# Expert feed-forward loop re-cut: first-layer pieces and second-layer tiles interleaved from one shared schedule on the tensor, scalar and vector engines

A Trainium2 kernel in raw Bass, reviewed for correctness before it was run.

## The reference

~~~python
import numpy as np
import jax
import jax.numpy as jnp
def _softmax(x, axis=-1):
    return jax.nn.softmax(x, axis=axis)
def _gelu(x):
    return jax.nn.gelu(x, approximate=True)
def _silu(x):
    return jax.nn.silu(x)
def _sigmoid(x):
    return jax.nn.sigmoid(x)
def _layernorm(x, axis=-1, eps=1e-05):
    m = jnp.mean(x, axis=axis, keepdims=True)
    v = jnp.var(x, axis=axis, keepdims=True)
    return (x - m) / jnp.sqrt(v + eps)
def _scatter_add(tgt, idx, src, axis=0):
    return tgt.at[idx].add(src)
def _segment_sum(src, seg, n):
    return jax.ops.segment_sum(src, seg, n)
kernel_name = 'mk_lm_tower_d1_tok_ids1024_r4_ae537c'
def setup_inputs(seed: int=0):
    np.random.seed(seed)
    _w = jnp.asarray
    def _rec_inputs():
        import jax
        import jax.numpy as jnp
        _rk = jax.random.key(seed)
        x = jax.random.randint(jax.random.fold_in(_rk, 1), (2, 2048), 0, 64, jnp.int32)
        return x
    x = _rec_inputs()
    def _L0_tok_setup():
        import jax, jax.numpy as jnp
        import numpy as np
        N_FFT = 64
        HOP = 64
        NUM_FREQ = N_FFT // 2 + 1
        def _stft_mag(sig, window):
            L = sig.shape[1]
            pad = N_FFT // 2
            x = jnp.pad(sig, ((0, 0), (pad, pad)), mode='reflect')
            n_frames = 1 + L // HOP
            idx = jnp.arange(n_frames)[:, None] * HOP + jnp.arange(N_FFT)[None, :]
            frames = x[:, idx] * window
            spec = jnp.fft.rfft(frames, axis=-1)
            r, im = (spec.real, spec.imag)
            m2 = r * r + im * im
            mag = jnp.where(m2 == 0, 0.0, jnp.sqrt(jnp.where(m2 == 0, 1.0, m2)))
            return (mag, n_frames)
        def _linear_interp_last(feat, out_len):
            in_len = feat.shape[-1]
            coord = jnp.clip((jnp.arange(out_len) + 0.5) * (in_len / out_len) - 0.5, 0.0, in_len - 1.0)
            i0 = jnp.floor(coord).astype(jnp.int32)
            i1 = jnp.minimum(i0 + 1, in_len - 1)
            w = (coord - i0).astype(feat.dtype)
            return feat[..., i0] * (1.0 - w) + feat[..., i1] * w
        key = jax.random.key(seed)
        k0, k1, k2 = jax.random.split(key, 3)
        B, L, V, d_model = (2, 256, 64, 256)
        d_emb = int(d_model * 0.7)
        d_stft = d_model - d_emb
        input_ids = jax.random.randint(k0, (B, L), 0, V)
        emb_table = jax.random.normal(k1, (V, d_emb), jnp.float32) * 0.02
        proj_w = jax.random.normal(k2, (d_stft, V * NUM_FREQ), jnp.float32) * 0.02
        proj_b = jnp.zeros((d_stft,), jnp.float32)
        n = jnp.arange(N_FFT, dtype=jnp.float32)
        window = 0.5 * (1.0 - jnp.cos(2.0 * jnp.pi * n / N_FFT))
        return {'input_ids': input_ids, 'emb_table': emb_table, 'proj_w': proj_w, 'proj_b': proj_b, 'window': window}
    _L0_tok_all = _L0_tok_setup()
    _L0_tok_in = {k: v for k, v in _L0_tok_all.items() if k in ('emb_table', 'proj_w', 'proj_b', 'window')}
    del _L0_tok_all
    def _L0_attn_setup():
        import jax, jax.numpy as jnp
        import numpy as np
        H = 256
        W_CTX = 2
        def _local_attention(x, Wq, bq, Wk, bk, Wv, bv):
            B, S, Hd = x.shape
            Q = x @ Wq + bq
            K = x @ Wk + bk
            V = x @ Wv + bv
            w = W_CTX
            win = 2 * w + 1
            idx = jnp.arange(S)[:, None] + jnp.arange(-w, w + 1)[None, :]
            valid = (idx >= 0) & (idx < S)
            idx_c = jnp.clip(idx, 0, S - 1)
            Kw = K[:, idx_c]
            Vw = V[:, idx_c]
            scores = jnp.einsum('bsh,bswh->bsw', Q, Kw) / jnp.sqrt(jnp.float32(Hd))
            scores = jnp.where(valid[None], scores, -jnp.inf)
            probs = jax.nn.softmax(scores, axis=-1)
            return jnp.einsum('bsw,bswh->bsh', probs, Vw)
        key = jax.random.key(seed)
        ks = jax.random.split(key, 7)
        B, S = (4, 512)
        sd = 1.0 / np.sqrt(H)
        inp = {'sequence_output': jax.random.normal(ks[0], (B, S, H), dtype=jnp.float32), 'Wq': jax.random.uniform(ks[1], (H, H), jnp.float32, -sd, sd), 'bq': jax.random.uniform(ks[2], (H,), jnp.float32, -sd, sd), 'Wk': jax.random.uniform(ks[3], (H, H), jnp.float32, -sd, sd), 'bk': jax.random.uniform(ks[4], (H,), jnp.float32, -sd, sd), 'Wv': jax.random.uniform(ks[5], (H, H), jnp.float32, -sd, sd), 'bv': jax.random.uniform(ks[6], (H,), jnp.float32, -sd, sd)}
        return inp
    _L0_attn_all = _L0_attn_setup()
    _L0_attn_in = {k: v for k, v in _L0_attn_all.items() if k in ('Wq', 'bq', 'Wk', 'bk', 'Wv', 'bv')}
    del _L0_attn_all
    def _L0_ffn_setup():
        import math
        import jax, jax.numpy as jnp
        import numpy as np
        E = 8
        K = 2
        CF = 1.25
        D = 256
        F = 512
        B, S = (4, 512)
        key = jax.random.key(seed)
        ks = jax.random.split(key, 8)
        sd = 1.0 / math.sqrt(D)
        sf = 1.0 / math.sqrt(F)
        return {'x': jax.random.normal(ks[0], (B, S, D), jnp.float32), 'router_w': jax.random.normal(ks[1], (D, E), jnp.float32) * sd, 'router_b': jnp.zeros((E,), jnp.float32), 'w1': jax.random.normal(ks[2], (E, D, F), jnp.float32) * sd, 'b1': jax.random.normal(ks[3], (E, F), jnp.float32) * 0.01, 'w2': jax.random.normal(ks[4], (E, F, D), jnp.float32) * sf, 'b2': jax.random.normal(ks[5], (E, D), jnp.float32) * 0.01}
    _L0_ffn_all = _L0_ffn_setup()
    _L0_ffn_in = {k: v for k, v in _L0_ffn_all.items() if k in ('router_w', 'router_b', 'w1', 'b1', 'w2', 'b2')}
    del _L0_ffn_all
    return {'x': x, 'L0_tok_emb_table': _L0_tok_in['emb_table'], 'L0_tok_proj_w': _L0_tok_in['proj_w'], 'L0_tok_proj_b': _L0_tok_in['proj_b'], 'L0_tok_window': _L0_tok_in['window'], 'L0_attn_Wq': _L0_attn_in['Wq'], 'L0_attn_bq': _L0_attn_in['bq'], 'L0_attn_Wk': _L0_attn_in['Wk'], 'L0_attn_bk': _L0_attn_in['bk'], 'L0_attn_Wv': _L0_attn_in['Wv'], 'L0_attn_bv': _L0_attn_in['bv'], 'L0_ffn_router_w': _L0_ffn_in['router_w'], 'L0_ffn_router_b': _L0_ffn_in['router_b'], 'L0_ffn_w1': _L0_ffn_in['w1'], 'L0_ffn_b1': _L0_ffn_in['b1'], 'L0_ffn_w2': _L0_ffn_in['w2'], 'L0_ffn_b2': _L0_ffn_in['b2']}
def reference(x, L0_tok_emb_table, L0_tok_proj_w, L0_tok_proj_b, L0_tok_window, L0_attn_Wq, L0_attn_bq, L0_attn_Wk, L0_attn_bk, L0_attn_Wv, L0_attn_bv, L0_ffn_router_w, L0_ffn_router_b, L0_ffn_w1, L0_ffn_b1, L0_ffn_w2, L0_ffn_b2):
    import jax
    import jax.numpy as jnp
    def _L0_tok_ref(input_ids, emb_table, proj_w, proj_b, window):
        import jax, jax.numpy as jnp
        import numpy as np
        N_FFT = 64
        HOP = 64
        NUM_FREQ = N_FFT // 2 + 1
        def _stft_mag(sig, window):
            L = sig.shape[1]
            pad = N_FFT // 2
            x = jnp.pad(sig, ((0, 0), (pad, pad)), mode='reflect')
            n_frames = 1 + L // HOP
            idx = jnp.arange(n_frames)[:, None] * HOP + jnp.arange(N_FFT)[None, :]
            frames = x[:, idx] * window
            spec = jnp.fft.rfft(frames, axis=-1)
            r, im = (spec.real, spec.imag)
            m2 = r * r + im * im
            mag = jnp.where(m2 == 0, 0.0, jnp.sqrt(jnp.where(m2 == 0, 1.0, m2)))
            return (mag, n_frames)
        def _linear_interp_last(feat, out_len):
            in_len = feat.shape[-1]
            coord = jnp.clip((jnp.arange(out_len) + 0.5) * (in_len / out_len) - 0.5, 0.0, in_len - 1.0)
            i0 = jnp.floor(coord).astype(jnp.int32)
            i1 = jnp.minimum(i0 + 1, in_len - 1)
            w = (coord - i0).astype(feat.dtype)
            return feat[..., i0] * (1.0 - w) + feat[..., i1] * w
        B, L = input_ids.shape
        V = emb_table.shape[0]
        word_embeds = emb_table[input_ids]
        sig = jax.nn.one_hot(input_ids, V, dtype=jnp.float32)
        sig = jnp.transpose(sig, (0, 2, 1)).reshape(B * V, L)
        mag, T = _stft_mag(sig, window)
        feat = mag.reshape(B, V, T, NUM_FREQ).transpose(0, 3, 1, 2)
        feat = feat.reshape(B, NUM_FREQ * V, T)
        up = _linear_interp_last(feat, L)
        stft_feat = jnp.transpose(up, (0, 2, 1))
        stft_enc = stft_feat @ proj_w.T + proj_b
        return jnp.concatenate([word_embeds, stft_enc], axis=-1)
    def _L0_attn_ref(sequence_output, Wq, bq, Wk, bk, Wv, bv):
        import jax, jax.numpy as jnp
        import numpy as np
        H = 256
        W_CTX = 2
        def _local_attention(x, Wq, bq, Wk, bk, Wv, bv):
            B, S, Hd = x.shape
            Q = x @ Wq + bq
            K = x @ Wk + bk
            V = x @ Wv + bv
            w = W_CTX
            win = 2 * w + 1
            idx = jnp.arange(S)[:, None] + jnp.arange(-w, w + 1)[None, :]
            valid = (idx >= 0) & (idx < S)
            idx_c = jnp.clip(idx, 0, S - 1)
            Kw = K[:, idx_c]
            Vw = V[:, idx_c]
            scores = jnp.einsum('bsh,bswh->bsw', Q, Kw) / jnp.sqrt(jnp.float32(Hd))
            scores = jnp.where(valid[None], scores, -jnp.inf)
            probs = jax.nn.softmax(scores, axis=-1)
            return jnp.einsum('bsw,bswh->bsh', probs, Vw)
        return _local_attention(sequence_output, Wq, bq, Wk, bk, Wv, bv)
    def _L0_ffn_ref(x, router_w, router_b, w1, b1, w2, b2):
        import math
        import jax, jax.numpy as jnp
        import numpy as np
        E = 8
        K = 2
        CF = 1.25
        D = 256
        F = 512
        B, S = (4, 512)
        b, s, d = x.shape
        xf = x.reshape(-1, d)
        T = b * s
        A = T * K
        cap = max(1, int(math.ceil(CF * A / E)))
        logits = xf @ router_w + router_b
        probs = jax.nn.softmax(logits, axis=-1)
        topk_p, topk_i = jax.lax.top_k(probs, K)
        topk_p = topk_p / jnp.clip(topk_p.sum(-1, keepdims=True), 1e-09)
        a_tok = jnp.repeat(jnp.arange(T), K)
        a_exp = topk_i.reshape(-1)
        a_w = topk_p.reshape(-1)
        order = jnp.argsort(a_exp)
        se, st, sw = (a_exp[order], a_tok[order], a_w[order])
        counts = jnp.bincount(se, length=E)
        starts = jnp.cumsum(counts) - counts
        rank = jnp.arange(A) - starts[se]
        keep = rank < cap
        slot = jnp.where(keep, se * cap + rank, E * cap)
        buf = jnp.zeros((E * cap + 1, d), x.dtype).at[slot].set(xf[st])
        buf = buf[:-1].reshape(E, cap, d)
        h = jax.nn.gelu(jnp.einsum('ecd,edf->ecf', buf, w1) + b1[:, None, :], approximate=False)
        eo = jnp.einsum('ecf,efd->ecd', h, w2) + b2[:, None, :]
        eo_flat = jnp.concatenate([eo.reshape(E * cap, d), jnp.zeros((1, d), x.dtype)], axis=0)
        w = jnp.where(keep, sw, 0.0)[:, None]
        out = jnp.zeros_like(xf).at[st].add(eo_flat[slot] * w)
        return out.reshape(b, s, d)
    h = _L0_tok_ref(x, L0_tok_emb_table, L0_tok_proj_w, L0_tok_proj_b, L0_tok_window)
    h = h + _L0_attn_ref(_layernorm(h, axis=-1), L0_attn_Wq, L0_attn_bq, L0_attn_Wk, L0_attn_bk, L0_attn_Wv, L0_attn_bv)
    h = h + _L0_ffn_ref(_layernorm(h, axis=-1), L0_ffn_router_w, L0_ffn_router_b, L0_ffn_w1, L0_ffn_b1, L0_ffn_w2, L0_ffn_b2)
    return h
_drawn_inputs = setup_inputs
def setup_inputs(seed=0):
    import zlib
    import numpy as np
    out = dict(_drawn_inputs(seed))
    spreads = {'L0_tok_proj_b': (0.0, 0.1), 'L0_ffn_router_b': (0.0, 0.1)}
    factors = {'L0_attn_Wq': 8.0,
     'L0_attn_bq': 38.272,
     'L0_attn_Wk': 8.0,
     'L0_attn_bk': 64.0,
     'L0_ffn_b1': 8.0,
     'L0_ffn_b2': 7.482}
    for name, (base, spread) in spreads.items():
        noise = np.random.default_rng([zlib.crc32(name.encode()), seed]).standard_normal(out[name].shape)
        drawn = base * np.exp(spread * noise) if base else spread * noise
        out[name] = jnp.asarray(drawn.astype(out[name].dtype))
    for name, factor in factors.items():
        out[name] = (out[name] * factor).astype(out[name].dtype)
    return out
~~~

## The kernel before

This version passed the check below.

Parts that the change does not touch are left out, as marked.

~~~python
from contextlib import ExitStack
import numpy as np
import concourse.bass as bass
from concourse import mybir
ALU = mybir.AluOpType
ACT = mybir.ActivationFunctionType
AX = mybir.AxisListType
F32 = mybir.dt.float32
F16 = mybir.dt.float16
BF16 = mybir.dt.bfloat16
I32 = mybir.dt.int32
P = 128
B, L = 2, 2048
TOK = B * L
V, NF, FR = 64, 33, 33
H, DE = 256, 179
DS = H - DE
NFP = 17
KZ = V + FR + 1
GRP, NG = 512, TOK // 512
NT = TOK // P
TPG = GRP // P
WCTX = 2
WIN = GRP + 2 * WCTX
KEYS = P + 2 * WCTX
EVEN = KZ - 2
HW = WIN // 2
OW = H + 8 + 1
E, FF = 8, 512
CAP = 1280
ST = CAP // P
HS = ST // 2
HALF = HS * P
CH = HALF // 2
FT = FF // P
STAGES = 10
EXTRA = 384
XB = 3
GB = 4
HALVES = 2 * E
RING = 16
ROW = H + 16
META = E + 1
FAR = 32768.0
CHUNKS = ((0, 2), (2, 2), (4, 2), (6, 1), (7, 1))
EPS = 1e-5
DFT_SCALE = 256.0
X_SCALE = 16.0
W_SCALE = 256.0
FRAMES_PER_BANK = 512 // (2 * NFP)
C_DFT = 0
C_IOTA = C_DFT + 4 * NFP
C_PART = C_IOTA + P
C_ID = C_PART + 1
C_TRI = C_ID + P
C_SUM = C_TRI + P
C_ROW97 = C_SUM + (NG // 2) ** 2
C_TOK = C_ROW97 + KZ
C_PREF = C_TOK + NT
C_BASE = C_PREF + E
C_LIM = C_BASE + E
C_DUMP = C_LIM + E
C_PAD = C_DUMP + 2 * NT
NCONST = C_PAD + ST
def wait(eng, sem, value):
    if isinstance(value, int) and value <= 0:
        return
    eng.wait_ge(sem, value)
def build(nc, ids_frames, ids_win, window, emb, proj_w, proj_b, wq, wk, wv, bqk, bv, wr, br,
          w1, b1, w2, b2, consts, frames_of, masks, out):
    with ExitStack() as ctx:
        def sb(name, shape, dt=F32):
            return ctx.enter_context(nc.sbuf_tensor(name, shape, dt))
        def sem(name):
            return ctx.enter_context(nc.semaphore(name))
# ... lines 76 to 196 left out
        bank = [ctx.enter_context(nc.psum_tensor(f"bank{i}", [P, 512], F32)) for i in range(8)]
        bank_s = [bank[0], bank[1]]
        ranks = bank[5][:, 0:8 * E]
        slot_rows = nc.dram_tensor("slot_rows", [E * CAP + 2 * TOK, ROW], F32, kind="Internal").ap()
        slot_x = slot_rows.bitcast(F16)
        inv_dram = nc.dram_tensor("inv_rows", [NG, WIN], F32, kind="Internal").ap()
# ... lines 203 to 229 left out
            "hout_ready", "scaled", "pair_hi", "stage_free"))
        var_chain, r_ready, x_hi, x_lo, rows_sent, fill_ready, filled = (sem(n) for n in (
            "var_chain", "r_ready", "x_hi", "x_lo", "rows_sent", "fill_ready", "filled"))
        rt_chain, logits_ready, exps_ready, counts_ready, ranks_done, ranks_read, slots_ready = (sem(n) for n in (
            "rt_chain", "logits_ready", "exps_ready", "counts_ready", "ranks_done", "ranks_read", "slots_ready"))
        l1_done, gelu_done, hi_ready, lo_ready = (sem(n) for n in (
            "l1_done", "gelu_done", "hi_ready", "lo_ready"))
        y_done, y_scaled, y_ready, b2_ready, misc_ready = (sem(n) for n in (
            "y_done", "y_scaled", "y_ready", "b2_ready", "misc_ready"))
        sent_low = [sem(f"sent_low{c}") for c in range(len(CHUNKS))]
        sent_high = [sem(f"sent_high{c}") for c in range(len(CHUNKS))]
        landed = [sem(f"landed{j}") for j in range(XB)]
        hout_sent = [sem(f"hout_sent{j}") for j in range(2)]
        scattered = [sem(f"scattered{j}") for j in range(2)]
        iota_f = con[:, C_IOTA:C_IOTA + P]
        part_f = con[:, C_PART:C_PART + 1]
        ident = con[:, C_ID:C_ID + P]
        def chunk_tiles(c):
            first, n = CHUNKS[c]
            return range(TPG * first, TPG * (first + n))
        def ended(g):
            return [c for c, (first, n) in enumerate(CHUNKS) if first + n - 1 == g]
        def chunk_of(n):
            return next(c for c in range(len(CHUNKS)) if n in chunk_tiles(c))
        w1_v = w1.rearrange("e (k p) f -> p e k f", p=P)
        w2_v = w2.rearrange("e (k p) f -> p e k f", p=P)
        def load_stage(eng, n):
            src, k = ((w1_v, 2), (w2_v, FT))[n % 2]
            eng.dma_start(stage[n].rearrange("p (k c) -> p k c", k=k), src[:, n // 2, :, :]
                          ).then_inc(ld_stage[n % STAGES], 16)
        block = ctx.enter_context(nc.Block())
        chunks = [(c, min(FRAMES_PER_BANK, B * FR - c)) for c in range(0, B * FR, FRAMES_PER_BANK)]
        dft_bank = [bank[4], bank[5], bank[6], bank[7], bank[0]]
        @block.sync
        def _(sp):
            sp.dma_start(ids_f, ids_frames).then_inc(ld_ids, 16)
            sp.dma_start(win_s[:, :], window).then_inc(ld_ids, 16)
            sp.dma_start(con[:, 0:C_PART], consts[:, 0:C_PART]).then_inc(ld_con_first, 16)
            sp.dma_start(ids, ids_win.partition_broadcast(V)).then_inc(ld_win, 16)
            sp.dma_start(con[:, C_PART:NCONST], consts[:, C_PART:NCONST]).then_inc(ld_con, 16)
            sp.wait_ge(t_zero, 1)
            for b in range(B):
                sp.dma_start(ta[0:V, b, 0:DE], emb).then_inc(ld_emb, 16)
            sp.dma_start(pw, proj_w).then_inc(ld_pw, 16)
            sp.dma_start(pbs[V:V + FR, :], proj_b.partition_broadcast(FR)).then_inc(ld_pw, 16)
            sp.dma_start(zall[V:V + 32, :, :], frames_of[0:32]).then_inc(ld_zc, 16)
            sp.dma_start(zall[V + 32:KZ, :, :], frames_of[32:FR + 1]).then_inc(ld_zc, 16)
            for dst, src in ((wq_s, wq), (wk_s, wk), (wv_s, wv), (wr_s[:, :, :], wr)):
                sp.dma_start(dst, src.rearrange("(k p) n -> p k n", p=P)).then_inc(ld_proj, 16)
            sp.dma_start(bqk_s[:, :, :], bqk).then_inc(ld_proj, 16)
            sp.dma_start(bv_s, bv).then_inc(ld_proj, 16)
            sp.dma_start(br_s[:, :], br.partition_broadcast(P)).then_inc(ld_proj, 16)
            sp.dma_start(b1s[:, :, :], b1).then_inc(ld_bias, 16)
            load_stage(sp, 0)
            load_stage(sp, 1)
# ... lines 285 to 297 left out
            def spread_inverse(g):
                wait(sp, u_ready, 2 * (g - 1))
                wait(sp, inv_landed, 32 * g)
                src = inv_dram[g:g + 1, :]
                sp.dma_start(inv_std[0:EVEN, g % 2, :], src.partition_broadcast(EVEN)).then_inc(inv_landed, 16)
# ... lines 303 to 317 left out
            for j in range(2):
                sp.wait_ge(hout_sent[j], 8 * NG)
            sp.dma_start(b2s, b2.partition_broadcast(P)).then_inc(ld_b2, 16)
            for c in range(len(CHUNKS)):
                sp.wait_ge(sent_low[c], 16 * len(chunk_tiles(c)))
            for k in range(HALVES):
                if k == 2:
                    for c in range(len(CHUNKS)):
                        sp.wait_ge(sent_high[c], 16 * len(chunk_tiles(c)))
                wait(sp, l1_done, 8 * (k - XB + 1))
                sp.dma_start_transpose(out=xT[:, k % XB, :, :],
                                       in_=slot_x[k * HALF:(k + 1) * HALF, 0:2 * H]).then_inc(landed[k % XB], 16)
                sp.dma_start(meta[:, k, :, :],
                             slot_rows.bitcast(I32)[k * HALF:(k + 1) * HALF, H:H + META].rearrange(
                                 "(s p) c -> p s c", p=P)).then_inc(landed[k % XB], 16)
        @block.gpsimd
        def _(pool):
            nc.gpsimd.memset(ta[:, :, :], 0.0).then_inc(t_zero, 1)
            nc.gpsimd.memset(tb[:, :, :], 0.0).then_inc(t_zero, 1)
            nc.gpsimd.memset(sixteen[:, :], X_SCALE).then_inc(t_zero, 1)
            def pair_low(n):
                dst = (w1s, w2s)[n % 2]
                pool.wait_ge(pair_hi, n + 1)
                nc.gpsimd.tensor_tensor(dst[:, 1, n // 2, :, :].rearrange("p k c -> p (k c)"), stage[n],
                                        dst[:, 0, n // 2, :, :].rearrange("p k c -> p (k c)"),
                                        ALU.subtract).then_inc(stage_free, 1)
            for n in range(2 * E):
                pair_low(n)
            pool.wait_ge(filled, 16 * (E + 1))
            def send_rows(c, side, tiles=None):
                pool.wait_ge(slots_ready, c + 1)
                for n in tiles or chunk_tiles(c):
                    pool.wait_ge(x_lo, n + 1)
                    nc.gpsimd.indirect_dma_start(
                        out=slot_rows,
                        out_offset=bass.IndirectOffsetOnAxis(ap=slots[:, side, n:n + 1], axis=0),
                        in_=x2w[:, n % RING, :], in_offset=None).then_inc((sent_low, sent_high)[side][c], 16)
            for c in (0, 1):
                send_rows(c, 0)
# ... lines 357 to 365 left out
            for k in range(HALVES):
                pool.wait_ge(landed[k % XB], 32 * (k // XB + 1))
                for j in range(2):
                    wait(pool, scattered[j], 80 * (k // 2))
                for s in range(HS):
                    pool.wait_ge(y_ready, HS * k + s + 1)
                    nc.gpsimd.indirect_dma_start(
                        out=out.rearrange("t p c -> (t p) c"),
                        out_offset=bass.IndirectOffsetOnAxis(ap=meta[:, k, s, 0:1], axis=0),
                        in_=y[:, k % 2, s, :], in_offset=None, compute_op=ALU.add).then_inc(scattered[k % 2], 16)
            for j in range(2):
                pool.wait_ge(scattered[j], 80 * E)
        @block.scalar
        def _(act):
# ... lines 380 to 397 left out
            nc.scalar.activation(mall[:, :, :].rearrange("p b k -> p (b k)"), bank[5][0:KZ, 0:B * KZ],
                                 ACT.Copy).then_inc(m_ready, 1)
            pair_high(2)
            act.wait_ge(q_done, 1)
            nc.scalar.activation(qT[:, :, :, :].rearrange("p j b k -> p (j b k)"), bank[6][:, 0:2 * B * KZ],
                                 ACT.Copy).then_inc(qk_copied, 1)
            act.wait_ge(k_done, 1)
            nc.scalar.activation(kT[:, :, :, :].rearrange("p j b k -> p (j b k)"), bank[7][:, 0:2 * B * KZ],
                                 ACT.Copy).then_inc(qk_copied, 1)
            pair_high(3)
            pair_high(4)
            act.wait_ge(b_done, 1)
            nc.scalar.activation(ball[:, :, :].rearrange("p b k -> p (b k)"), bank[4][0:KZ, 0:B * KZ],
                                 ACT.Copy, scale=H ** -0.5).then_inc(b_ready, 1)
            for half in range(2):
                for n in (range(5, 8), range(8, 12))[half]:
                    pair_high(n)
                act.wait_ge(zm_used, NG // 2 * (half + 1))
                wait(act, rinv_ready, half)
                for hf in range(2):
                    nc.scalar.activation(sd[:, hf, :], bank[2 + hf][0:NG // 2, 0:HW], ACT.Sqrt, scale=1.0 / H,
                                         bias=epsr[0:NG // 2, 0:1]).then_inc(sd_ready, 1)
            act.wait_ge(fill_ready, 2)
            for e in range(E):
# ... lines 422 to 425 left out
            def copy_g(g):
                act.wait_ge(g_done, g + 1)
                wait(act, s_done, g)
                nc.scalar.activation(gT, bank[4][0:KZ, :], ACT.Copy).then_inc(g_ready, 1)
            def copy_ut(g):
                act.wait_ge(ut_done, g + 1)
                wait(act, mix_done, g)
                nc.scalar.activation(ut[:, 0:TPG, :].rearrange("p t k -> p (t k)"), bank[5][:, 0:TPG * KZ],
                                     ACT.Copy).then_inc(ut_ready, 1)
                nc.scalar.activation(ut[0:2 * WCTX, TPG, :], bank[5][0:2 * WCTX, TPG * KZ:(TPG + 1) * KZ],
                                     ACT.Copy).then_inc(ut_ready, 1)
            def exps(g, t):
                if t == 0:
                    act.wait_ge(nmax_ready, g + 1)
                    wait(act, pt_done, g)
                nc.scalar.activation(pr[:, t, :], sm[:, t, :], ACT.Exp, bias=nmx[:, t:t + 1],
                                     accum_out=psum_row[:, t:t + 1]).then_inc(exp_done, 1)
            def copy_prT(g):
                act.wait_ge(pt_done, g + 1)
                wait(act, mix_done, g)
                nc.scalar.activation(prT, bank[3][:, :], ACT.Copy).then_inc(prT_ready, 1)
                nc.scalar.activation(prE.rearrange("p t q -> p (t q)"), bank[7][0:2 * WCTX, EXTRA:EXTRA + TPG * 32],
                                     ACT.Copy).then_inc(prT_ready, 1)
            def rows_high(c, tiles):
                act.wait_ge(r_ready, c + 1)
                act.wait_ge(filled, 16 * (E + 1))
                for n in tiles:
# ... lines 453 to 456 left out
                    nc.scalar.activation(x2[:, n % RING, 0:H], hc[:, n, 0:H], ACT.Copy,
                                         scale=r16[:, n:n + 1]).then_inc(x_hi, 1)
            def residual_rows(g):
                wait(act, hout_sent[g % 2], 16 * (g // 2))
                for t in range(TPG):
                    n = TPG * g + t
                    act.wait_ge(hc_ready, n + 1)
                    nc.scalar.activation(hout[:, g % 2, t, :], hc[:, n, 0:H], ACT.Identity,
                                         bias=hc[:, n, OW - 1:OW]).then_inc(hout_ready, 1)
            def route_exps(c):
                n = len(chunk_tiles(c))
                act.wait_ge(logits_ready, c + 1)
                nc.scalar.activation(ex[:, 0:n, :], lg[:, 0:n, :], ACT.Exp).then_inc(exps_ready, 1)
            def attend(g):
                more, more2 = g + 1 < NG, g + 2 < NG
                act.wait_ge(mix_done, g + 1)
                wait(act, o_done, TPG * g)
                nc.scalar.activation(yT, bank[2][0:KZ, :], ACT.Copy).then_inc(mix_ready, 1)
                if more:
                    copy_ut(g + 1)
# ... lines 477 to 480 left out
                for t, then_exps in enumerate(((0, 1), (2, 3), (), ())):
                    n = TPG * g + t
                    act.wait_ge(o_done, n + 1)
                    nc.scalar.activation(hc[:, n, :], bank[6 + t % 2][:, 0:OW], ACT.Copy).then_inc(hc_ready, 1)
                    if more:
                        for to in then_exps:
# ... lines 487 to 490 left out
                    copy_g(g + 2)
                for c in ended(g - 2):
                    tiles = chunk_tiles(c)
                    if len(tiles) > TPG:
                        rows_high(c, tiles[6:])
                for c in ended(g - 1):
                    tiles = chunk_tiles(c)
                    rows_high(c, tiles if len(tiles) == TPG else tiles[:6])
                residual_rows(g)
            copy_g(0)
            pair_high(12)
            copy_ut(0)
            for t in range(TPG):
                exps(0, t)
            pair_high(13)
            copy_prT(0)
            copy_g(1)
            pair_high(14)
            pair_high(15)
            for g in range(NG):
                attend(g)
            last = len(CHUNKS) - 1
            route_exps(last)
            rows_high(last, chunk_tiles(last))
            def gelus(k):
                e = k // 2
                for f in range(FT):
                    for c in range(2):
                        n = 8 * k + 2 * f + c
                        act.wait_ge(l1_done, n + 1)
                        wait(act, lo_ready, n - GB + 1)
                        nc.scalar.activation(gel[:, n % GB, :], bank[n % 4][:, 0:CH], ACT.Gelu,
                                             bias=b1s[:, e, f:f + 1],
                                             scale=1.0 / (X_SCALE * W_SCALE)).then_inc(gelu_done, 1)
            def weighted(k):
                e = k // 2
                act.wait_ge(landed[k % XB], 32 * (k // XB + 1))
                wait(act, scattered[k % 2], 80 * e)
                for s in range(HS):
                    n = HS * k + s
                    act.wait_ge(y_done, n + 1)
                    nc.scalar.activation(y[:, k % 2, s, :], bank[4 + n % 4][:, 0:H], ACT.Copy,
                                         scale=metaf[:, k, s, 1 + e:2 + e]).then_inc(y_scaled, 1)
            act.wait_ge(ld_bias, 16)
            gelus(0)
            for k in range(1, HALVES - 1):
                gelus(k)
                weighted(k - 1)
            weighted(HALVES - 2)
            gelus(HALVES - 1)
            weighted(HALVES - 1)
        @block.vector
        def _(dve):
            chain = {}
            def then(ins, s):
                chain[id(s)] = chain.get(id(s), 0) + 1
                ins.then_inc(s, 1)
                dve.wait_ge(s, chain[id(s)])
            dve.wait_ge(ld_con_first, 16)
            dve.wait_ge(ld_ids, 32)
            wdf = wd.rearrange("p a b -> p (a b)")
            then(nc.vector.tensor_scalar(wdf, con[:, C_DFT:C_DFT + 4 * NFP], win_s[:, 0:1], DFT_SCALE,
                                         ALU.mult, ALU.mult), wd_chain)
            then(nc.vector.tensor_copy(wd_hi.rearrange("p a b -> p (a b)"), wdf), wd_chain)
            nc.vector.tensor_copy(wd16[0:V, :, :], wd_hi[0:V, :, :]).then_inc(wd_ready, 1)
            nc.vector.tensor_tensor(wd16[V:P, :, :], wd[V:P, :, :], wd_hi[V:P, :, :],
                                    ALU.subtract).then_inc(wd_ready, 1)
            for first, n in chunks:
                nc.vector.tensor_tensor(
                    onehot[:, first:first + n, :],
                    ids_f[:, first:first + n].unsqueeze(2).to_broadcast([P, n, V]),
                    con[:, C_IOTA:C_IOTA + V].unsqueeze(1).to_broadcast([P, n, V]),
                    ALU.is_equal).then_inc(oh_ready, 1)
            dve.wait_ge(ld_win, 16)
            dve.wait_ge(ld_con, 16)
# ... lines 566 to 577 left out
            dve.wait_ge(sq_done, len(chunks))
            nc.vector.tensor_tensor(m2, sq[:, :, 0, :], sq[:, :, 1, :], ALU.add).then_inc(m2_done, 1)
            dve.wait_ge(m2_done, 1)
            nc.vector.tensor_scalar(sq_floor, m2.rearrange("p f j -> p (f j)"), 1e-30, None,
                                    ALU.max).then_inc(m2_done, 1)
            dve.wait_ge(root_done, 1)
            nc.vector.scalar_tensor_tensor(mag.rearrange("p j f -> p f j"), m2, 0.0, root, ALU.is_gt,
                                           ALU.mult).then_inc(mag_done, 1)
            dve.wait_ge(ld_pw, 32)
            dve.wait_ge(ld_emb, 32)
# ... lines 588 to 593 left out
            def centre(tab_ap, src, m, chain_sem, done):
# ... lines 595 to 597 left out
                nc.vector.tensor_tensor(tab_ap[:, :, 0:H], src,
                                        tmean[:, m + 1, :].unsqueeze(2).to_broadcast([KZ, B, H]),
                                        ALU.subtract).then_inc(done, 1)
                nc.vector.tensor_copy(tab_ap[:, :, OW - 1], tmean[:, m + 1, :]).then_inc(done, 1)
            centre(ta, ta[:, :, 0:H], 0, t_chain, ta_centred)
# ... lines 603 to 611 left out
            def times_z(g):
# ... lines 613 to 616 left out
                for hf in range(2):
                    nc.vector.tensor_tensor(to[:, hf, :], bank[bk + hf][0:KZ, 0:HW],
                                            zall[:, g, hf * HW:(hf + 1) * HW], ALU.mult).then_inc(zm_ready, 1)
            def invert(half):
                dve.wait_ge(sd_ready, 2 * (half + 1))
                wait(dve, rows_sent, 16 * half)
                nc.vector.reciprocal(rinv.rearrange("p h w -> p (h w)"),
                                     sd.rearrange("p h w -> p (h w)")).then_inc(rinv_ready, 1)
# ... lines 625 to 635 left out
            def normed(g):
                dve.wait_ge(b_ready, 1)
                wait(dve, ut_done, g)
                nc.vector.tensor_copy(bcur, ball[:, g // (NG // B), :]).then_inc(u_ready, 1)
                dve.wait_ge(one_landed, 16)
                dve.wait_ge(inv_landed, 32 * (g + 1))
                nc.vector.tensor_tensor(u, zall[:, g, :], inv_std[:, g % 2, :], ALU.mult).then_inc(u_ready, 1)
            def scores(g):
                dve.wait_ge(s_done, g + 1)
                wait(dve, exp_done, TPG * g)
                m = mask[:, g % 4, :, :]
                for hf in range(2):
                    nc.vector.tensor_tensor(sm[:, 2 * hf:2 * hf + 2, :],
                                            bank_s[hf][:, 0:2 * KEYS].rearrange("p (t k) -> p t k", t=2),
                                            m[:, 2 * hf:2 * hf + 2, :], ALU.add).then_inc(masked, 1)
                dve.wait_ge(masked, 2 * (g + 1))
                nc.vector.tensor_reduce(mx, sm, AX.X, ALU.max).then_inc(max_ready, 1)
                dve.wait_ge(max_ready, g + 1)
                nc.vector.tensor_scalar(nmx, mx, -1.0, None, ALU.mult).then_inc(nmax_ready, 1)
            def probs(g):
                dve.wait_ge(exp_done, TPG * (g + 1))
                nc.vector.reciprocal(prec, psum_row).then_inc(rec_ready, 1)
                dve.wait_ge(rec_ready, g + 1)
                nc.vector.tensor_tensor(pr, pr, prec.unsqueeze(2).to_broadcast([P, TPG, KEYS]),
                                        ALU.mult).then_inc(probs_ready, 1)
            def queries(g):
                wait(dve, o_done, TPG * g)
# ... lines 663 to 729 left out
            def second_choice(c):
# ... lines 731 to 747 left out
                dve.wait_ge(rt_chain, done)
                tt(counts[:, at_, :], a, b, ALU.add).then_inc(counts_ready, 1)
                done = step(nc.vector.reciprocal(wa[:, 0:n], den[:, 0:n]))
                dve.wait_ge(rt_chain, done)
# ... lines 752 to 765 left out
            def places(c):
# ... lines 767 to 772 left out
                dve.wait_ge(rt_chain, done)
                stt(w_, f, FAR, rank, ALU.mult, ALU.add).then_inc(ranks_read, 1)
                dve.wait_ge(ranks_read, c + 1)
                done = step(tt(both[:, :, 0:n, :], oh[:, :, 0:n, :],
# ... lines 777 to 786 left out
                if c + 1 < len(CHUNKS):
# ... lines 788 to 792 left out
                    dve.wait_ge(rt_chain, done)
            def rows_low(c, tiles):
                for n in tiles:
                    dve.wait_ge(x_hi, n + 1)
                    row = x2[:, n % RING, :]
                    stt(row[:, H:2 * H], hc[:, n, 0:H], r16[:, n:n + 1], row[:, 0:H],
                        ALU.mult, ALU.subtract).then_inc(x_lo, 1)
            def attend(g):
                more, more2 = g + 1 < NG, g + 2 < NG
# ... lines 802 to 820 left out
                    places(c)
                    rows_low(c, chunk_tiles(c)[:4])
                    for c_ in ended(g):
                        first_choice(c_)
            normed(0)
            dve.wait_ge(lr_done, 1)
            for n, dst in enumerate((ta, tb)):
                nc.vector.tensor_copy(dst[:, :, H:H + E],
                                      bank[3][0:KZ, n * B * E:(n + 1) * B * E].rearrange(
                                          "p (b e) -> p b e", b=B)).then_inc(tabs_ready, 1)
            invert(1)
            dve.wait_ge(ld_mask, 16)
            scores(0)
            normed(1)
            queries(0)
            probs(0)
            for g in range(NG):
                attend(g)
            last = len(CHUNKS) - 1
            second_choice(last)
            rows_low(last, chunk_tiles(last))
            places(last)
            dve.wait_ge(ld_b2, 16)
            ts(b2s, b2s, X_SCALE * W_SCALE, None, ALU.mult).then_inc(b2_ready, 1)
            def pairs(k):
                if k == 0:
                    dve.wait_ge(sent_high[last], 16 * len(chunk_tiles(last)))
                wait(dve, y_done, HS * (k - 1))
                for f in range(FT):
                    for c in range(2):
                        n = 8 * k + 2 * f + c
                        dve.wait_ge(gelu_done, n + 1)
                        cols = slice(c * CH, (c + 1) * CH)
                        ts(hT[:, k % 2, 0, f, cols], gel[:, n % GB, :], X_SCALE, None, ALU.mult).then_inc(hi_ready, 1)
                        dve.wait_ge(hi_ready, n + 1)
                        stt(hT[:, k % 2, 1, f, cols], gel[:, n % GB, :], X_SCALE, hT[:, k % 2, 0, f, cols],
                            ALU.mult, ALU.subtract).then_inc(lo_ready, 1)
            def biased(k):
                e = k // 2
                for s in range(HS):
                    dve.wait_ge(y_scaled, HS * k + s + 1)
                    stt(y[:, k % 2, s, :], b2s[:, e, :], metaf[:, k, s, 1 + e:2 + e], y[:, k % 2, s, :],
                        ALU.mult, ALU.add).then_inc(y_ready, 1)
            dve.wait_ge(b2_ready, 1)
            pairs(0)
            for k in range(1, HALVES - 1):
                pairs(k)
                biased(k - 1)
            biased(HALVES - 2)
            pairs(HALVES - 1)
            biased(HALVES - 1)
        @block.tensor
        def _(pe):
            mm = nc.tensor.matmul
            pe.wait_ge(wd_ready, 2)
            for c, (first, n) in enumerate(chunks):
                pe.wait_ge(oh_ready, c + 1)
                for f in range(n):
                    for par in range(2):
                        last = mm(dft_bank[c][64 * par:64 * par + 64, f * 2 * NFP:(f + 1) * 2 * NFP],
                                  onehot[:, first + f, :], wd16[:, par, :], start=True, stop=True)
                last.then_inc(dft_done, 1)
            pe.wait_ge(mag_done, 1)
            pe.wait_ge(ld_pw, 32)
            for b in range(B):
                for j in range(NFP):
                    kk = P if j < NFP - 1 else V
                    last = mm(bank[1][V:V + FR, b * DS:(b + 1) * DS], mag[0:kk, j, b * FR:(b + 1) * FR],
                              pw[0:kk, j, :], start=(j == 0), stop=(j == NFP - 1))
            last.then_inc(enc_done, 1)
            pe.wait_ge(ta_centred, 2)
            for kt in range(2):
                for b in range(B):
                    at_ = (kt * B + b) * KZ
                    last = nc.tensor.transpose(bank[4][:, at_:at_ + KZ], ta[:, b, kt * P:(kt + 1) * P],
# ... lines 896 to 965 left out
            def table_times_u(g):
                pe.wait_ge(u_ready, 2 * (g + 1))
                wait(pe, g_ready, g)
                mm(bank[4][0:KZ, :], bcur, u[:, WCTX:WCTX + GRP], start=True, stop=True).then_inc(g_done, 1)
            def scores(g):
                pe.wait_ge(g_ready, g + 1)
                wait(pe, masked, 2 * g)
                for t in range(TPG):
                    last = mm(bank_s[t // 2][:, (t % 2) * KEYS:(t % 2 + 1) * KEYS], gT[:, t * P:(t + 1) * P],
                              u[:, t * P:t * P + KEYS], start=True, stop=True)
                last.then_inc(s_done, 1)
                wait(pe, ut_ready, 2 * g)
                for t in range(TPG):
                    nc.tensor.transpose(bank[5][:, t * KZ:(t + 1) * KZ], u[:, t * P:(t + 1) * P],
# ... lines 980 to 982 left out
            def turn_probs(g):
                pe.wait_ge(probs_ready, g + 1)
                if g == 0:
                    pe.wait_ge(tabs_ready, 2)
                wait(pe, prT_ready, 2 * g)
                wait(pe, hc_ready, TPG * g)
                for t in range(TPG):
                    nc.tensor.transpose(bank[3][:, t * P:(t + 1) * P], pr[:, t, 0:P], ident)
# ... lines 991 to 993 left out
            def mix(g):
                pe.wait_ge(prT_ready, 2 * (g + 1))
                pe.wait_ge(ut_ready, 2 * (g + 1))
                wait(pe, mix_ready, g)
                for t in range(TPG):
                    mm(bank[2][0:KZ, t * P:(t + 1) * P], ut[:, t, :], prT[:, t * P:(t + 1) * P],
# ... lines 1000 to 1003 left out
            def residual(g):
# ... lines 1005 to 1007 left out
                for t in range(TPG):
                    wait(pe, hc_ready, TPG * g + t - 1)
                    mm(bank[6 + t % 2][:, 0:OW], zq[:, t * P:(t + 1) * P], ta_b, start=True, stop=False)
                    mm(bank[6 + t % 2][:, 0:OW], yT[:, t * P:(t + 1) * P], tb_b, start=False,
# ... lines 1012 to 1026 left out
                       cells[:, t:t + 1, :].to_broadcast([P, n - 1 - t, E]), start=False, stop=False)
                mm(ranks[:, 0:n * E].rearrange("p (t e) -> p t e", e=E), ones_b[0:1, :],
                   base_b[0:1, :].unsqueeze(1).to_broadcast([1, n, E]), start=False, stop=True).then_inc(ranks_done, 1)
            def attend(g):
                more, more2 = g + 1 < NG, g + 2 < NG
                mix(g)
                if more:
                    for c in ended(g - 2):
                        pe.wait_ge(ranks_read, c + 1)
                    scores(g + 1)
                residual(g)
                if more:
                    turn_probs(g + 1)
                if more2:
                    table_times_u(g + 2)
                for c in ended(g - 1):
                    rank(c)
            table_times_u(0)
            scores(0)
            turn_probs(0)
            table_times_u(1)
            for g in range(NG):
                attend(g)
            rank(len(CHUNKS) - 1)
            def layer1(k):
                e = k // 2
                pe.wait_ge(landed[k % XB], 32 * (k // XB + 1))
                for f in range(FT):
                    for c in range(2):
                        n = 8 * k + 2 * f + c
                        wait(pe, gelu_done, n - 3)
                        for kt in range(2):
                            for wp, xp in ((0, 0), (0, 1), (1, 0)):
                                last = mm(bank[n % 4][:, 0:CH], w1s[:, wp, e, kt, f * P:(f + 1) * P],
                                          xT[:, k % XB, 2 * xp + kt, c * CH:(c + 1) * CH],
                                          start=(kt == 0 and wp == 0 and xp == 0), stop=(kt == 1 and wp == 1))
                        last.then_inc(l1_done, 1)
            def layer2(k):
                e = k // 2
                pe.wait_ge(lo_ready, 8 * (k + 1))
                for s in range(HS):
                    n = HS * k + s
                    wait(pe, y_scaled, n - 3)
                    for f in range(FT):
                        for hp, wp in ((0, 0), (0, 1), (1, 0)):
                            last = mm(bank[4 + n % 4][:, 0:H], hT[:, k % 2, hp, f, s * P:(s + 1) * P],
                                      w2s[:, wp, e, f, :],
                                      start=(f == 0 and hp == 0 and wp == 0), stop=(f == FT - 1 and hp == 1))
                    last.then_inc(y_done, 1)
            pe.wait_ge(stage_free, 2 * E)
            layer1(0)
            for k in range(1, HALVES - 1):
                layer1(k)
                layer2(k - 1)
            layer2(HALVES - 2)
            layer1(HALVES - 1)
            layer2(HALVES - 1)
def constants():
    con = np.zeros((P, NCONST), np.float32)
    n = np.arange(V)
    dft = np.zeros((V, 2, 2, NFP), np.float64)
    for par in range(2):
        for j in range(NFP):
            f = 2 * j + par
            if f < NF:
                turn = (f * n) % V
                dft[:, par, 0, j] = np.cos(2 * np.pi * turn / V)
                dft[:, par, 1, j] = np.where(turn % (V // 2) == 0, 0.0, -np.sin(2 * np.pi * turn / V))
                dft[:, par, 0, j] = np.where(turn % (V // 2) == V // 4, 0.0, dft[:, par, 0, j])
    con[:, C_DFT:C_DFT + 4 * NFP] = np.tile(dft.reshape(V, -1), (2, 1))
    con[:, C_IOTA:C_IOTA + P] = np.arange(P)
    con[:, C_PART] = np.arange(P)
    con[:, C_ID:C_ID + P] = np.eye(P)
    con[:, C_TRI:C_TRI + P] = np.triu(np.ones((P, P)), 1)
    for g in range(NG // 2):
        con[:, C_SUM + g * (NG // 2) + g] = 1.0
    con[0, C_ROW97 + KZ - 1] = 1.0
    con[:, C_TOK:C_TOK + NT] = np.arange(NT) * P + np.arange(P)[:, None]
    con[:, C_PREF:C_PREF + E] = E - np.arange(E)
    con[:, C_BASE:C_BASE + E] = CAP * np.arange(E)
    con[:, C_LIM:C_LIM + E] = CAP * (np.arange(E) + 1)
# ... lines 1108 to 1132 left out
def kernel(**inputs):
# ... lines 1134 to 1139 left out
    ids_frames = np.ascontiguousarray(
        np.tile(np.stack([padded[:, f * V:f * V + V] for f in range(FR)], 1).reshape(B * FR, V).T, (2, 1)))
# ... lines 1142 to 1149 left out
    arrays = {
        "ids_frames": ids_frames, "ids_win": ids_win, "window": np.tile(a["L0_tok_window"].reshape(V, 1), (2, 1)),
# ... lines 1152 to 1158 left out
    aps = [nc.dram_tensor(name, v.shape, mybir.dt.from_np(v.dtype), kind="ExternalInput").ap()
           for name, v in arrays.items()]
    out = nc.dram_tensor("out", (NT + ST, P, H), F32, kind="ExternalOutput").ap()
# ... lines 1162 to 1165 left out
~~~

## The change

The expert stage used to run a whole half of layer 1 and then a whole earlier half of layer 2, which gave each engine long bursts and long waits. The change issues both layers piece by piece: after selected layer-1 pieces of half `k`, the table `TILES_AFTER` names one output tile of half `k-1` or `k` to finish. Pieces now run column block first (`c = j // FT`), so output tiles 0 and 1 can start once four hidden pieces are ready instead of eight. All three engines walk the same `tiles_after(k, j)` list, so counts and bank rotation stay aligned.

~~~diff
--- before.py
+++ after.py
@@ -42,8 +42,9 @@
 ROW = H + 16
 META = E + 1
 FAR = 32768.0
 CHUNKS = ((0, 2), (2, 2), (4, 2), (6, 1), (7, 1))
+TILES_AFTER = {1: (-1, 2), 2: (-1, 3), 4: (-1, 4), 5: (0, 0), 7: (0, 1)}
 EPS = 1e-5
 DFT_SCALE = 256.0
 X_SCALE = 16.0
 W_SCALE = 256.0
@@ -250,8 +251,14 @@
         def ended(g):
             return [c for c, (first, n) in enumerate(CHUNKS) if first + n - 1 == g]
         def chunk_of(n):
             return next(c for c in range(len(CHUNKS)) if n in chunk_tiles(c))
+        def tiles_after(k, j):
+            back, s = TILES_AFTER.get(j, (0, None))
+            tiles = [(k + back, s)] if s is not None and k + back >= 0 else []
+            if (k, j) == (HALVES - 1, 2 * FT - 1):
+                tiles += [(k, s) for s in range(2, HS)]
+            return tiles
         w1_v = w1.rearrange("e (k p) f -> p e k f", p=P)
         w2_v = w2.rearrange("e (k p) f -> p e k f", p=P)
         def load_stage(eng, n):
             src, k = ((w1_v, 2), (w2_v, FT))[n % 2]
@@ -511,35 +518,30 @@
                 attend(g)
             last = len(CHUNKS) - 1
             route_exps(last)
             rows_high(last, chunk_tiles(last))
-            def gelus(k):
-                e = k // 2
-                for f in range(FT):
-                    for c in range(2):
-                        n = 8 * k + 2 * f + c
-                        act.wait_ge(l1_done, n + 1)
-                        wait(act, lo_ready, n - GB + 1)
-                        nc.scalar.activation(gel[:, n % GB, :], bank[n % 4][:, 0:CH], ACT.Gelu,
-                                             bias=b1s[:, e, f:f + 1],
-                                             scale=1.0 / (X_SCALE * W_SCALE)).then_inc(gelu_done, 1)
-            def weighted(k):
-                e = k // 2
-                act.wait_ge(landed[k % XB], 32 * (k // XB + 1))
-                wait(act, scattered[k % 2], 80 * e)
-                for s in range(HS):
-                    n = HS * k + s
-                    act.wait_ge(y_done, n + 1)
-                    nc.scalar.activation(y[:, k % 2, s, :], bank[4 + n % 4][:, 0:H], ACT.Copy,
-                                         scale=metaf[:, k, s, 1 + e:2 + e]).then_inc(y_scaled, 1)
+            def gelu(k, j):
+                e, c, f = k // 2, j // FT, j % FT
+                n = 8 * k + j
+                act.wait_ge(l1_done, n + 1)
+                wait(act, lo_ready, n - GB + 1)
+                nc.scalar.activation(gel[:, n % GB, :], bank[n % 4][:, 0:CH], ACT.Gelu,
+                                     bias=b1s[:, e, f:f + 1],
+                                     scale=1.0 / (X_SCALE * W_SCALE)).then_inc(gelu_done, 1)
+            def weighted(k, s):
+                e, n = k // 2, HS * k + s
+                if s == 0:
+                    act.wait_ge(landed[k % XB], 32 * (k // XB + 1))
+                    wait(act, scattered[k % 2], 80 * e)
+                act.wait_ge(y_done, n + 1)
+                nc.scalar.activation(y[:, k % 2, s, :], bank[4 + n % 4][:, 0:H], ACT.Copy,
+                                     scale=metaf[:, k, s, 1 + e:2 + e]).then_inc(y_scaled, 1)
             act.wait_ge(ld_bias, 16)
-            gelus(0)
-            for k in range(1, HALVES - 1):
-                gelus(k)
-                weighted(k - 1)
-            weighted(HALVES - 2)
-            gelus(HALVES - 1)
-            weighted(HALVES - 1)
+            for k in range(HALVES):
+                for j in range(2 * FT):
+                    gelu(k, j)
+                    for tile in tiles_after(k, j):
+                        weighted(*tile)
         @block.vector
         def _(dve):
             chain = {}
             def then(ins, s):
@@ -841,35 +843,32 @@
             rows_low(last, chunk_tiles(last))
             places(last)
             dve.wait_ge(ld_b2, 16)
             ts(b2s, b2s, X_SCALE * W_SCALE, None, ALU.mult).then_inc(b2_ready, 1)
-            def pairs(k):
-                if k == 0:
+            def pair(k, j):
+                c, f = j // FT, j % FT
+                n = 8 * k + j
+                if n == 0:
                     dve.wait_ge(sent_high[last], 16 * len(chunk_tiles(last)))
-                wait(dve, y_done, HS * (k - 1))
-                for f in range(FT):
-                    for c in range(2):
-                        n = 8 * k + 2 * f + c
-                        dve.wait_ge(gelu_done, n + 1)
-                        cols = slice(c * CH, (c + 1) * CH)
-                        ts(hT[:, k % 2, 0, f, cols], gel[:, n % GB, :], X_SCALE, None, ALU.mult).then_inc(hi_ready, 1)
-                        dve.wait_ge(hi_ready, n + 1)
-                        stt(hT[:, k % 2, 1, f, cols], gel[:, n % GB, :], X_SCALE, hT[:, k % 2, 0, f, cols],
-                            ALU.mult, ALU.subtract).then_inc(lo_ready, 1)
-            def biased(k):
+                if j == 0:
+                    wait(dve, y_done, HS * (k - 1))
+                dve.wait_ge(gelu_done, n + 1)
+                cols = slice(c * CH, (c + 1) * CH)
+                ts(hT[:, k % 2, 0, f, cols], gel[:, n % GB, :], X_SCALE, None, ALU.mult).then_inc(hi_ready, 1)
+                dve.wait_ge(hi_ready, n + 1)
+                stt(hT[:, k % 2, 1, f, cols], gel[:, n % GB, :], X_SCALE, hT[:, k % 2, 0, f, cols],
+                    ALU.mult, ALU.subtract).then_inc(lo_ready, 1)
+            def biased(k, s):
                 e = k // 2
-                for s in range(HS):
-                    dve.wait_ge(y_scaled, HS * k + s + 1)
-                    stt(y[:, k % 2, s, :], b2s[:, e, :], metaf[:, k, s, 1 + e:2 + e], y[:, k % 2, s, :],
-                        ALU.mult, ALU.add).then_inc(y_ready, 1)
+                dve.wait_ge(y_scaled, HS * k + s + 1)
+                stt(y[:, k % 2, s, :], b2s[:, e, :], metaf[:, k, s, 1 + e:2 + e], y[:, k % 2, s, :],
+                    ALU.mult, ALU.add).then_inc(y_ready, 1)
             dve.wait_ge(b2_ready, 1)
-            pairs(0)
-            for k in range(1, HALVES - 1):
-                pairs(k)
-                biased(k - 1)
-            biased(HALVES - 2)
-            pairs(HALVES - 1)
-            biased(HALVES - 1)
+            for k in range(HALVES):
+                for j in range(2 * FT):
+                    pair(k, j)
+                    for tile in tiles_after(k, j):
+                        biased(*tile)
         @block.tensor
         def _(pe):
             mm = nc.tensor.matmul
             pe.wait_ge(wd_ready, 2)
@@ -1047,41 +1046,36 @@
             table_times_u(1)
             for g in range(NG):
                 attend(g)
             rank(len(CHUNKS) - 1)
-            def layer1(k):
-                e = k // 2
-                pe.wait_ge(landed[k % XB], 32 * (k // XB + 1))
+            def layer1(k, j):
+                e, c, f = k // 2, j // FT, j % FT
+                n = 8 * k + j
+                if j == 0:
+                    pe.wait_ge(landed[k % XB], 32 * (k // XB + 1))
+                wait(pe, gelu_done, n - 3)
+                for kt in range(2):
+                    for wp, xp in ((0, 0), (0, 1), (1, 0)):
+                        last = mm(bank[n % 4][:, 0:CH], w1s[:, wp, e, kt, f * P:(f + 1) * P],
+                                  xT[:, k % XB, 2 * xp + kt, c * CH:(c + 1) * CH],
+                                  start=(kt == 0 and wp == 0 and xp == 0), stop=(kt == 1 and wp == 1))
+                last.then_inc(l1_done, 1)
+            def layer2(k, s):
+                e, n = k // 2, HS * k + s
+                pe.wait_ge(lo_ready, 8 * k + (FT if (s + 1) * P <= CH else 2 * FT))
+                wait(pe, y_scaled, n - 3)
                 for f in range(FT):
-                    for c in range(2):
-                        n = 8 * k + 2 * f + c
-                        wait(pe, gelu_done, n - 3)
-                        for kt in range(2):
-                            for wp, xp in ((0, 0), (0, 1), (1, 0)):
-                                last = mm(bank[n % 4][:, 0:CH], w1s[:, wp, e, kt, f * P:(f + 1) * P],
-                                          xT[:, k % XB, 2 * xp + kt, c * CH:(c + 1) * CH],
-                                          start=(kt == 0 and wp == 0 and xp == 0), stop=(kt == 1 and wp == 1))
-                        last.then_inc(l1_done, 1)
-            def layer2(k):
-                e = k // 2
-                pe.wait_ge(lo_ready, 8 * (k + 1))
-                for s in range(HS):
-                    n = HS * k + s
-                    wait(pe, y_scaled, n - 3)
-                    for f in range(FT):
-                        for hp, wp in ((0, 0), (0, 1), (1, 0)):
-                            last = mm(bank[4 + n % 4][:, 0:H], hT[:, k % 2, hp, f, s * P:(s + 1) * P],
-                                      w2s[:, wp, e, f, :],
-                                      start=(f == 0 and hp == 0 and wp == 0), stop=(f == FT - 1 and hp == 1))
-                    last.then_inc(y_done, 1)
+                    for hp, wp in ((0, 0), (0, 1), (1, 0)):
+                        last = mm(bank[4 + n % 4][:, 0:H], hT[:, k % 2, hp, f, s * P:(s + 1) * P],
+                                  w2s[:, wp, e, f, :],
+                                  start=(f == 0 and hp == 0 and wp == 0), stop=(f == FT - 1 and hp == 1))
+                last.then_inc(y_done, 1)
             pe.wait_ge(stage_free, 2 * E)
-            layer1(0)
-            for k in range(1, HALVES - 1):
-                layer1(k)
-                layer2(k - 1)
-            layer2(HALVES - 2)
-            layer1(HALVES - 1)
-            layer2(HALVES - 1)
+            for k in range(HALVES):
+                for j in range(2 * FT):
+                    layer1(k, j)
+                    for tile in tiles_after(k, j):
+                        layer2(*tile)
 def constants():
     con = np.zeros((P, NCONST), np.float32)
     n = np.arange(V)
     dft = np.zeros((V, 2, 2, NFP), np.float64)
~~~

## The check

The check is the build for the chip, then a run in the instruction-level simulator with its race detector on. The run must end, and the outputs must be finite and agree with the reference within bounds. The ways it can end:

A. it passes
B. a data race: two accesses to the same memory (SBUF, PSUM or DRAM) that nothing orders, a PSUM bank conflict among them
C. a semaphore race: a wait that different increments can meet, or an increment or clear that is not ordered with a wait and can change what the wait sees
D. deadlock or hang: instructions wait on each other for ever, whether the build finds the cycle, the simulator stops, or the run times out
E. NaN or inf turns up in an output or on the way
F. wrong values: finite, but they differ from the reference by more than the check allows
G. a read of memory that was never written or still holds another tile's data, or an access out of bounds
H. the build refuses the kernel: no space, an operand or instruction that the hardware rules do not allow, or a check of the builder such as low-precision accumulation
I. the chip stops the program with an error

## The review, before the run

Numbers used: HS=5, FT=4, CH=320, HALVES=16, GB=4, XB=3. There are 128 pieces (n = 8k+j) and 80 tiles (n = 5k+s).

**Schedule.** For each k the order is (k-1,2) after j=1, (k-1,3) after j=2, (k-1,4) after j=4, (k,0) after j=5 and (k,1) after j=7. The `k + back >= 0` test drops the three negative tiles at k=0. At (15,7) the list is (15,1), (15,2), (15,3), (15,4). Tile numbers therefore run 0 to 79 in order, each once, on all three engines. `s is not None` keeps s=0, and the comprehension's `s` is local.

**Early read of hT, the riskiest new wait.** `layer2` waits for `8 * k + (FT if (s + 1) * P <= CH else 2 * FT)`.
- Tiles 0 and 1 end at columns 128 and 256, inside the first 320, and pieces j=0..3 are exactly c=0 for every f.
- Tile 2 covers 256–384 and waits for all eight, as do tiles 3 and 4.
- The high part is covered because the vector engine waits on `hi_ready` before the low part, whose increment is `lo_ready`.
- While tiles 0 and 1 are read, the vector engine writes columns 320–639, which are disjoint bytes.

**hT reuse.** `wait(dve, y_done, HS * (k - 1))` at j=0 means tile (k-2,4) has finished. The tensor engine issues that tile after piece (k-1,4), so the wait can be met.

**Layer-1 banks and gel.** Piece n writes bank n%4 after `gelu_done` n-3, so the read of n-4 is done. `gelu` n writes gel[n%4] after `lo_ready` n-3. All engines use the same c, f and n.

**Layer-2 banks.** Tile n uses bank 4+n%4 after `y_scaled` n-3. This holds because tile order is monotone. Accumulation groups are whole within one bank.

**First use of banks 4–7, now earlier.** Tile (0,0) follows piece 5 and `lo_ready` 4.
- Bank 5 held `ranks`. Its last read increments `ranks_read`, which the vector engine waits for itself before any `pair`.
- The last copies from banks 6 and 7 into hc are awaited by the scalar engine through `hc_ready` in `residual_rows`, before its `gelu` pieces.
- Banks 4 and 5 were closed earlier by `g_ready` and `ut_ready`.

**y and meta.** `weighted(k, 0)` waits for `landed` and for `scattered[k % 2]` at 80·(k//2). Five scatters of 16 per half give 80. Later s values follow in program order. `biased` waits `5k+s+1`, and the scatter loop on gpsimd sees the same `y_ready` order.

**xT.** The sync engine's `l1_done` 8·(k-2) still means half k-3 is fully consumed, since eight increments per half remain.

**Deadlock.** Every cross-engine wait points to the same or an earlier schedule position.
- At one position the chain is layer1, gelu, pair, then layer2, weighted, biased.
- At the tail, tile (15,2) needs `lo_ready` 128. `pair(15,7)` comes before any `biased` at that position, and `gelu(15,7)` before any `weighted`.
- Tile 79 needs `y_scaled` 76, which is tile (15,0), issued at j=5.
- `weighted(k,0)` needs the scatters of half k-2, whose last `biased` stands at position (k-1,4).

**Numerics.** Operands, scales and accumulation order within each group are unchanged.

**Least trusted place.** The FFN buffers probably share SBUF with earlier ones, and the allocation is not shown. Formerly `weighted(1)` ran after `gelus(2)`, hence after `landed[2]` and every `sent_high`. Now y[:,1,0] and y[:,1,1] are written before half 2. That would matter only if they overlap x2 rows still being sent. The first half of y never had that protection, and `sent_high[last]` is still awaited at n == 0 ahead of every hT write and every later y write. An overlap that only this order protected is unlikely.

Chances: A 88%, B 6%, C 1%, D 2%, E 0.5%, F 1%, G 0.5%, H 0.5%, I 0.5%.

Forecast: A.

## The result

The version passed the check. It also gave the right result on a Trainium2 chip.

## Which parts matter

Each of these was run through the same check:

- the change without its part at lines 515 to 541 (from `def gelus(k):`) of the kernel before: deadlocked ("DeadlockException: Deadlock detected! / simulate(): machine quiescent with 52 timeline(s) still parked — deadlock: /   core 0 I-1392: parked on SemWait { wait: SyncWait { sync_type: semaphore, id: 196, ant_name: Some("l1_done"), wait_mode: sem_ge_imm, wait_value: Some(11), wait_reg: None }, receive_overhead_ns: 4 }")
- the change without its part at lines 845 to 871 (from `def pairs(k):`) of the kernel before: failed with a data race ("RaceCondition: Single-core race (core 0) / READ(reg_h) without proper synchronization with prior op WRITE(reg_h) which is DVE instruction #426, but this READ is only synchronized with DVE instructions through #425. / Prior Instruction I-2795 : DVE TensorScalarPtr wait:S[gelu_done]>=5 out=[dt.float16@reg_h_set+1280:[[16960, 128], [1, 320]]] in=[dt.float32@reg_a_set:[[8960, 128], [1, 320]], 16] op0=AluOpType.mult reverse0=False op1=AluOpType.bypass reverse1=False apply_transpose=False is_tensor_scalar_addr=False is_scalar_tensor_tensor=False is_tensor_tens")
- the change without its part at lines 1051 to 1083 (from `def layer1(k):`) of the kernel before: deadlocked ("DeadlockException: Deadlock detected! / simulate(): machine quiescent with 53 timeline(s) still parked — deadlock: /   core 0 I-1381: parked on SemWait { wait: SyncWait { sync_type: semaphore, id: 200, ant_name: Some("y_done"), wait_mode: sem_ge_imm, wait_value: Some(1), wait_reg: None }, receive_overhead_ns: 8 }")

## Why

The kernel holds because the tensor, scalar and vector engines issue pieces and tiles from one list, `for tile in tiles_after(k, j)`, and the waits between these three engines count along that list. Pieces are n = 8k+j and tiles are n = 5k+s. Both rise by one on all three engines, so bank `n % 4`, bank `4 + n % 4` and `gel[:, n % GB, :]` rotate together. The runs with one engine's part left out show that the three parts must go together.

**Early read of `hT`.** Tiles 0 and 1 need only `lo_ready` 8k+4, through `FT if (s + 1) * P <= CH else 2 * FT`. They end at columns 128 and 256, inside the first block of 320. With `c, f = j // FT, j % FT`, the first four pieces are c=0 for all four f, which is all these tiles read of `hT`.

The run with the old `pairs` confirms this. There n = 8k+2f+c, so pieces 0 to 3 cover f=0 and f=1 only. The printed write waits for `gelu_done` 5, so it is the high part of piece 4, which is f=2, c=0 in the old order. Its offset 1280 equals 2·640 elements, and its length 320 is CH. The read was ordered only through the instruction before it. By count, that is the low part of piece 3, which brings `lo_ready` to 4. Lowering tile 2's wait to four pieces would open the same kind of gap, since it ends at column 384 (not run).

**Deadlock with the old scalar part.** Code order on each engine:
- Scalar: all of `gelus(1)`, pieces 8 to 15, then `weighted(0)`.
- Vector: `pair(0,5)`, `biased(0,0)`, `pair(0,6)`.
- Tensor: `layer1(1,1)`, `layer2(0,2)`, `layer1(1,2)`.

The vector engine stops at `biased(0,0)`, waiting for `y_scaled` 1 from `weighted(0)`, so `lo_ready` stays at 6. The tensor engine stops at tile (0,2), which needs 8, so `l1_done` stays at 10. The scalar engine at piece 10 waits for 11, the printed value.

**Deadlock with the old tensor part.** Code order:
- Tensor: all of `layer1(1)`, then `layer2(0)`.
- Scalar: `gelu(0,5)`, `weighted(0,0)`, `gelu(0,6)`.

The scalar engine waits at `weighted(0,0)` for `y_done` 1, the printed value, with `gelu_done` at 6. The tensor engine at piece 10 needs `gelu_done` 7, and `layer2(0)` comes later still. In both deadlocks only the first parked wait is printed. The other ends are counted from the code.

**Reuse.** The tensor and scalar waits on `gelu_done` n-3, `lo_ready` n-3 and `y_scaled` n-3 each close the use four steps back. `wait(dve, y_done, HS * (k - 1))` at j=0 closes half k-2 before its `hT` slot is written again. `scattered[k % 2]` at 80·(k//2) closes the `y` slot.

**Tail.** The extra list at `(HALVES - 1, 2 * FT - 1)` issues the last three tiles. Without it the `y_ready` count would end at 77 while gpsimd waits for 78 (not run).

**Not settled.** No run removes a single wait, so none is shown to be necessary on its own. The `y` allocation is not printed. The passing run reported no conflict there, but does not show which waits keep it safe. No timing is printed, so any gain in speed is open.

## On a chip

The detector covers the orderings that the simulator models, and the one chip result adds a correct answer under real timing but no proof for other timings. The Trainium skill's PSUM page says the hardware neither arbitrates nor stalls when two engines meet in one bank and quadrant, so safety there rests on the code's waits for banks 0–3 and 4–7. Speed on the chip is not shown.

## The review in hindsight

The forecast was right. The deciding step was the count for the early read: tiles 0 and 1 end inside 320, "pieces j=0..3 are exactly c=0 for every f", and tile 2 waits for all eight. The run with the old vector part failed at that dependency. The second useful step was the claim that every cross-engine wait points to the same or an earlier schedule position. The two deadlocks show what happens when one engine leaves that schedule.

One suspicion was set aside rather than closed. For the earlier `y` writes the review said an overlap "is unlikely" and leaned on `sent_high[last]`. Each chunk has its own `sent_high` semaphore, and the Trainium skill's page on DMA bandwidth and descriptors says that the ordering an author has is a DMA's own completion semaphore, not the queue it was placed on. That semaphore counts no other chunk's sends, and the review did not say why the wait would cover them. The passing run reports no conflict, so the forecast stands, but the lines that allocate `y` or guard the ring are not shown, so what keeps these writes safe stays open.

## What to carry to other kernels

When a loop is re-cut on engines that hand work to each other, write out each engine's new order and check that every wait is met at an earlier position, or at the same one with no cycle inside it; one engine left in the old order deadlocked in two of the three runs. When a wait is lowered to a partial count, list which slices those first increments cover in the producer's loop order: four pieces sufficed with the column block outermost and raced with it innermost. A counting semaphore says how many pieces are done; which ones they are follows from the producer's loop order.
